# A change to a kernel

A Trainium2 kernel in raw Bass for eight cores. Each change is traced through the code before it is run; then its result is given, and at the end why.

## The inputs

From the reference program:

~~~python
kernel_name = 'mk_decoder_preln_d1_seqx_r8_67efe1'
~~~

The reference program's inputs, by name, type and shape, before any split over the cores:

~~~text
x: float32 [8, 256, 128]
ctx_1024: float32 [8, 256, 128]
mask_SxS2_ff0: float32 [256, 256]
L0_attn_qk_w: float32 [128, 256]
L0_attn_qk_b: float32 [256]
L0_attn_v_w: float32 [128, 128]
L0_attn_cproj_w: float32 [128, 128]
L0_attn_resid_gain: float32 [1, 16, 1, 1]
L0_attn_skip_gain: float32 [1, 16, 1, 1]
L0_attn_centre_gain: float32 [1, 16, 1, 1]
L0_xattn_qkv_base_w: float32 [384, 384]
L0_xattn_qkv_spline_w: float32 [384, 384, 8]
L0_xattn_qkv_scaler: float32 [384, 384]
L0_xattn_out_base_w: float32 [128, 128]
L0_xattn_out_spline_w: float32 [128, 128, 8]
L0_xattn_out_scaler: float32 [128, 128]
L0_ffn_w_gate: int32 [384, 128]
L0_ffn_w_up: int32 [384, 128]
L0_ffn_w_down: int32 [128, 384]
~~~

## The kernel

This version passes the check below. Parts that the changes do not touch are left out, as marked.

~~~python
from contextlib import ExitStack
import numpy as np
import concourse.bass as bass
from concourse import mybir
from concourse.alu_op_type import AluOpType as ALU
ACT = mybir.ActivationFunctionType
F32 = mybir.dt.float32
F32R = mybir.dt.float32r
BF16 = mybir.dt.bfloat16
I32 = mybir.dt.int32
AX = mybir.AxisListType
CORES, S, D, H = 8, 256, 128, 16
P = 128
NT = S // P
HD = D // H
HL = 4
HG = H // HL
FIRST_ADDED = 2
HALVES = 2
ROWS = P // HL
QROWS = 3 * HD
KROWS = QROWS + 2
NB = 8
KP = NB + 1
FT = 3
LEAST = -3.0e38
NEG = -1.0e30
EPS = 1e-5
H_GRID = 0.4
SCALE = 1.0 / float(np.sqrt(HD))
RSQRT_MAGIC = float(0x5F3759DF)
CUBIC = 3.0 / 8.0
RSQRT_SCALE = -0.5 * CUBIC**3
PLANE_ORDER = [k + n for k in range(NB // 2) for n in (0, NB // 2)]
def constants():
# ... lines 36 to 53 left out
    blocks = np.tile(np.repeat(np.eye(HG), P, axis=1), (2, 1))
# ... lines 55 to 70 left out
    def by_tile(a):
        a = np.tile(np.repeat(a, 2, axis=1).T, (H, 1)).reshape(P, NT, 1, P)
        return np.concatenate([a * SCALE, a], axis=2)
# ... lines 74 to 80 left out
COL, COLS, CAUSAL, SEL, ROPE, UNIFORM, BLOCKS = constants()
NCOL = COLS.shape[1]
class Event:
    def __init__(self, sem, per=1, unit=1):
        self.sem, self.per, self.unit = sem, per, unit
    def at(self, t, n=None):
        return (t * self.per + (self.per if n is None else n)) * self.unit
def build(nc, a, out):
    with ExitStack() as ctx:
        def sb(name, shape, dt=F32):
            return ctx.enter_context(nc.sbuf_tensor(name, shape, dt))
        def sem(name):
            return ctx.enter_context(nc.semaphore(name))
        def event(name, per=1, unit=1):
            return Event(sem(name), per, unit)
        def await_(eng, ev, t, n=None):
            eng.wait_ge(ev.sem, ev.at(t, n))
        banks = [ctx.enter_context(nc.psum_tensor(f"bank{n}", [P, 512], F32)) for n in range(8)]
# ... lines 99 to 101 left out
        def col(name):
            c = S + P + COL[name]
            return first[:, c:c + 1]
# ... lines 105 to 134 left out
        def kan_w(n, c):
            return spl[:, n, c] if c < NB else base[:, n]
# ... lines 137 to 158 left out
        def keep_clock(pe, n, bank):
            for _ in range(n):
                nc.tensor.matmul(bank[:], ident_b[:], causal_b[:, 0].unsqueeze(1).broadcast_to([P, HG, P]),
                                 start=True, stop=True, skip_group_check=True)
        def warm_up(pe, n, bank):
            for _ in range(n):
                nc.tensor.matmul(bank[:], idle_in[:, 0:P], idle_in[:], start=True, stop=True, skip_group_check=True)
        def keep_clock_beside(pe, n, bank, first_col):
            for _ in range(n):
                nc.tensor.matmul(bank[:, first_col:512], idle_in[:, 0:P], idle_in[:, first_col:512], start=False, stop=True, skip_group_check=True)
        class Norm:
# ... lines 170 to 179 left out
                def parts(t):
                    v = self.v[t]
                    return [v[:, 0:6], v[:, 6:8], v[:, 6:7], v[:, 7:8]] + [v[:, n:n + 1] for n in range(8, 15)]
# ... lines 183 to 221 left out
            def pe(self, pe, t):
                await_(pe, self.normed, t)
                nc.tensor.transpose(self.bank_of[t][:, 0:P], self.xn[t][:], ident).then_inc(self.turned.sem, 1)
            def act(self, act, t):
                await_(act, self.turned, t)
                nc.scalar.activation(self.xt[:, t], self.bank_of[t][:, 0:P], ACT.Copy, scale=RSQRT_SCALE).then_inc(self.out.sem, 1)
        probs = [sb(f"probs{n}", [P, NT * HG * P]) for n in range(2)]
        o_lane = [sb(f"o_lane{t}", [P, HL, P]) for t in range(NT)]
# ... lines 230 to 233 left out
        class Attention:
# ... lines 235 to 257 left out
            def turned(self, t, half):
                bank, c = self.turn_place[t][half]
                return bank[0:H // HALVES, c:c + P]
            def turn_max(self, t, half):
                heads = slice(half * H // HALVES, (half + 1) * H // HALVES)
                nc.tensor.transpose(self.turned(t, half), self.row_max[t][:, heads], ident).then_inc(self.m_turned.sem, 1)
            def act_split_max(self, act, t, half):
                await_(act, self.m_turned, t, half + 1)
                nc.scalar.activation(self.max_hi[t][half][:], self.turned(t, half), ACT.Copy, scale=self.sign).then_inc(self.m_hi.sem, 1)
            def dve_split_max(self, dve, t, half):
                await_(dve, self.m_hi, t, half + 1)
                nc.vector.scalar_tensor_tensor(out=self.max_lo[t][half][:], in0=self.turned(t, half), scalar=self.sign,
                                               in1=self.max_hi[t][half][:].bitcast(F32), op0=ALU.mult, op1=ALU.subtract).then_inc(self.m_lo.sem, 1)
            def sp_place_max(self, sp, t, half):
                lanes = P // HALVES
                for row, src, made in ((QROWS, self.max_hi[t][half], self.m_hi), (QROWS + 1, self.max_lo[t][half], self.m_lo)):
                    await_(sp, made, t, half + 1)
                    sp.dma_start(self.q_stack[half * lanes + row:(half + 1) * lanes:ROWS, t, :, :].bitcast(F32),
                                 src[:].bitcast(F32)).then_inc(self.m_placed[half].sem, 16)
            def turn_out(self, t):
                for lane in range(HL):
                    last = nc.tensor.transpose(self.out_banks[t][:, lane * P:(lane + 1) * P], self.o_lane[t][:, lane, :], ident)
                last.then_inc(self.o_turned.sem, 1)
            def dve_divide(self, dve, t):
                await_(dve, self.o_turned, t)
                o = self.out_banks[t][:].rearrange("p (l g r) -> p l g r", l=HL, g=HG)
                rsum = self.rsum[t][:].rearrange("p (l g) -> p l g", l=HL)
                nc.vector.reciprocal(rsum, o[:, :, :, HD]).then_inc(self.o_rsum.sem, 1)
                await_(dve, self.o_rsum, t)
                nc.vector.tensor_tensor(self.o_tok[t][:].rearrange("p (g l d) -> p l g d", g=HG, l=HL), o[:, :, :, 0:HD],
                                        rsum.unsqueeze(3).broadcast_to([P, HL, HG, HD]), ALU.mult).then_inc(self.o_norm.sem, 1)
            def pe_flip(self, pe, t):
                await_(pe, self.o_norm, t)
                nc.tensor.transpose(self.flip_banks[t][:, 0:P], self.o_tok[t][:], ident).then_inc(self.flipped.sem, 1)
            def act_flip_out(self, act, t):
                await_(act, self.flipped, t)
                nc.scalar.activation(self.o_feat[:, t], self.flip_banks[t][:, 0:P], ACT.Copy).then_inc(self.flipped_out.sem, 1)
        class SelfAttention(Attention):
            UNITS = [(0, 0, 0), (0, 1, 0), (1, 0, 1), (1, 0, 0), (1, 1, 1), (1, 1, 0)]
# ... lines 297 to 306 left out
            def max_blocks(self, t, part):
                ng = HG // (t + 1)
                return part * ng, ng
            def pe_max(self, pe, u):
                t, pair, part = self.maxed[u]
                g0, ng = self.max_blocks(t, part)
                n_keys = (t + 1) * P
                o = [bank[:].rearrange("p (g k) -> p g k", g=ng) for bank in self.max_banks[u % 2]]
                if u == 0 or self.maxed[u - 1][0] != t:
                    await_(pe, self.q_ready, t)
                    await_(pe, self.k_ready, t)
                if u >= 2:
                    pe.wait_ge(self.s_max.sem, 2 * (u - 1))
                elif u == 1:
                    await_(pe, self.q_ready, 1)
                for l in range(2):
                    nc.tensor.matmul(o[l][:, :, n_keys - P:n_keys], ident_b[:], causal_b[:, 0].unsqueeze(1).broadcast_to([P, ng, P]),
                                     start=True, stop=False, skip_group_check=True)
                for g in range(ng):
                    for l in range(2):
                        r = (2 * pair + l) * ROWS
                        last = nc.tensor.matmul(o[l][:, g, :].rearrange("p (t k) -> p t k", k=P), self.q_stack[r:r + QROWS, t, g0 + g, :],
                                                self.k_stack[r:r + QROWS, 0:t + 1, g0 + g, :], start=False, stop=(g == ng - 1), skip_group_check=True)
                        if g == ng - 1:
                            last.then_inc(self.s_ready.sem, 1)
            def dve_max(self, dve, u, l):
                t, pair, part = self.maxed[u]
                g0, ng = self.max_blocks(t, part)
                h = (2 * pair + l) * HG + g0
                dve.wait_ge(self.s_ready.sem, 2 * u + l + 1)
                o = self.max_banks[u % 2][l][:].rearrange("p (g k) -> p g k", g=ng)
                nc.vector.tensor_reduce(self.row_max[t][:, h:h + ng], o, AX.X, ALU.max, negate=True).then_inc(self.s_max.sem, 1)
            def pe_turn_max(self, pe, t, half):
                if t or half:
                    pe.wait_ge(self.m_lo.sem, t * HALVES + half)
                pe.wait_ge(self.s_max.sem, 2 * (2 if half else 1) if t == 0 else 2 * (6 if half else 4))
                self.turn_max(t, half)
            def bank_of(self, u, l):
                t, pair, kt = self.UNITS[u]
                return self.score_banks[t][0 if t == 0 or kt else 1][l]
            def probs_of(self, t, lane, kt):
                return self.probs[lane % 2][:, kt * HG * P:(kt + 1) * HG * P]
            def pe_masks(self, pe, u):
                t, pair, kt = self.UNITS[u]
                if t == 0 and pair:
                    await_(pe, self.e_done, 0)
                elif t and pair:
                    await_(pe, self.e_done, u - 2)
                elif t:
                    pe.wait_ge(self.s_max.sem, 10 if kt else 12)
                if kt == t:
                    for l in range(2):
                        nc.tensor.matmul(self.bank_of(u, l)[:].rearrange("p (g q) -> p g q", g=HG), ident_b[:],
                                         causal_b[:, 1].unsqueeze(1).broadcast_to([P, HG, P]), start=True, stop=False, skip_group_check=True)
            def pe_scores(self, pe, u):
                t, pair, kt = self.UNITS[u]
                await_(pe, self.m_placed[pair], t)
                for g in range(HG):
                    for l in range(2):
                        r = (2 * pair + l) * ROWS
                        o = self.bank_of(u, l)[:].rearrange("p (g q) -> p g q", g=HG)
                        last = nc.tensor.matmul(o[:, g, :], self.k_stack[r:r + KROWS, kt, g, :], self.q_stack[r:r + KROWS, t, g, :],
                                                start=(g == 0 and kt != t), stop=True, skip_group_check=True)
                        if g == HG - 1:
                            last.then_inc(self.e_ready.sem, 1)
            def act_exp(self, act, u):
                t, pair, kt = self.UNITS[u]
                done = {1: 1, 3: 3, 4: 5}.get(u, 0)
                for l in range(2):
                    await_(act, self.e_ready, u, l + 1)
                    if done or u == 5:
                        act.wait_ge(self.pv.sem, (done if u != 5 else 5) + l)
                    nc.scalar.activation(self.probs_of(t, 2 * pair + l, kt), self.bank_of(u, l)[:], ACT.Exp).then_inc(self.e_done.sem, 1)
            def pe_values(self, pe, t, pair):
                if pair == 0:
                    await_(pe, self.v_ready, t)
                await_(pe, self.e_done, (0 if t == 0 else 3) + pair * (t + 1))
                for l in range(2):
                    lane = 2 * pair + l
                    for kt in range(t + 1):
                        for g in range(HG):
                            last = nc.tensor.matmul(self.values_bank[g * ROWS:(g + 1) * ROWS, lane * P:(lane + 1) * P],
                                                    self.v_aug[:, kt, g * HL + lane, :],
                                                    self.probs_of(t, lane, kt).rearrange("p (g q) -> p g q", g=HG)[:, g, :],
                                                    start=(kt == 0), stop=(kt == t), tile_position=(0, g * ROWS), skip_group_check=True)
                    last.then_inc(self.pv.sem, 1)
            def act_values(self, act, t):
                act.wait_ge(self.pv.sem, HL * (t + 1))
                nc.scalar.activation(self.o_lane[t][:].rearrange("p l q -> p (l q)"), self.values_bank[:], ACT.Copy).then_inc(self.pv_out.sem, 1)
            def pe_turn_out(self, pe, t):
                await_(pe, self.pv_out, t)
                self.turn_out(t)
        class CrossAttention(Attention):
# ... lines 400 to 410 left out
            PARTS = 2
            def max_parts(self, lane):
                ng = HG // self.PARTS
                return [(lane * self.PARTS + n, n * ng, ng) for n in range(self.PARTS)]
            def pe_max(self, pe, t, lane, part=None, fill=0, bank=None):
                r = lane * ROWS
                for n, g0, ng in self.max_parts(lane) if part is None else [self.max_parts(lane)[part]]:
                    o = banks[n % 2][:].rearrange("p (g k) -> p g k", g=ng)
                    if lane == 0:
                        await_(pe, self.q_ready, n)
                        await_(pe, self.k_ready, n)
                    if n >= 2:
                        pe.wait_ge(self.s_max[t].sem, n - 1)
                    elif t:
                        pe.wait_ge(self.s_max[t - 1].sem, HL * self.PARTS - 1 + n)
                    for g in range(ng):
                        last = nc.tensor.matmul(o[:, g, :].rearrange("p (t k) -> p t k", k=P), self.q_stack[r:r + QROWS, t, g0 + g, :],
                                                self.k_stack[r:r + QROWS, 0:NT, g0 + g, :],
                                                start=(g == 0), stop=(g == ng - 1), skip_group_check=True)
                    last.then_inc(self.s_ready[t].sem, 1)
                    keep_clock(pe, fill, bank)
# ... lines 432 to 440 left out
            def pe_turn_max(self, pe, t, half):
                if half:
                    await_(pe, self.m_lo, t, half)
                pe.wait_ge(self.s_max[t].sem, HL * self.PARTS // HALVES * (half + 1))
                self.turn_max(t, half)
            def bank_of(self, lane, kt):
                return self.score_banks[(lane % 2) * NT + kt]
            def probs_of(self, lane, kt):
                return self.probs[lane % 2][:, kt * HG * P:(kt + 1) * HG * P]
            def pe_masks(self, pe, t, lane, key_tiles=range(NT), fill=0):
                free = t * HL + lane - 1
                if free >= 1:
                    pe.wait_ge(self.e_done.sem, free)
                warm_up(pe, fill, self.bank_of(lane, key_tiles[0]))
                for kt in key_tiles:
                    if self.added_by_dve(t, lane, kt):
                        continue
                    o = self.bank_of(lane, kt)[:].rearrange("p (g q) -> p g q", g=HG)
                    for half in range(2):
                        nc.tensor.matmul(o, ident_r[:], mask_k[:, half, kt, t * P:(t + 1) * P].unsqueeze(1).broadcast_to([P, HG, P]),
                                         start=(half == 0), stop=False, skip_group_check=True)
            def added_by_dve(self, t, lane, kt):
                return kt == NT - 1 and t * HL + lane >= FIRST_ADDED
            def pe_scores(self, pe, t, lane):
                await_(pe, self.m_placed[lane // (HL // HALVES)], t)
                for kt in reversed(range(NT)):
                    for g in range(HG):
                        for l in (lane, lane + 1):
                            r = l * ROWS
                            o = self.bank_of(l, kt)[:].rearrange("p (g q) -> p g q", g=HG)
                            added = self.added_by_dve(t, l, kt)
                            last = nc.tensor.matmul(o[:, g, :], self.k_stack[r:r + KROWS, kt, g, :], self.q_stack[r:r + KROWS, t, g, :],
                                                    start=(g == 0 and added), stop=True, skip_group_check=True)
                            if g == HG - 1 and added:
                                last.then_inc(self.unmasked.sem, 1)
                            if g == HG - 1 and kt == 0:
                                last.then_inc(self.e_ready.sem, 1)
            def dve_mask(self, dve, t, lane):
                n, kt = t * HL + lane - FIRST_ADDED, NT - 1
                await_(dve, self.unmasked, n)
                o = self.bank_of(lane, kt)[:].rearrange("p (g q) -> p g q", g=HG)
                nc.vector.tensor_tensor(o, o, mask_t[:, kt, t * P:(t + 1) * P].unsqueeze(1).broadcast_to([P, HG, P]), ALU.add).then_inc(self.mask_added.sem, 1)
            def act_exp(self, act, t, lane):
                n = t * HL + lane
                await_(act, self.e_ready, t, lane + 1)
                if n >= 2:
                    act.wait_ge(self.pv.sem, n - 1)
                for kt in range(NT):
                    if self.added_by_dve(t, lane, kt):
                        await_(act, self.mask_added, n - FIRST_ADDED)
                    last = nc.scalar.activation(self.probs_of(lane, kt), self.bank_of(lane, kt)[:], ACT.Exp)
                last.then_inc(self.e_done.sem, 1)
            def pe_values(self, pe, t, lane):
                n = t * HL + lane
                if lane == 0:
                    await_(pe, self.v_ready, NT - 1)
                await_(pe, self.e_done, t, lane + 1)
                if n:
                    pe.wait_ge(self.pv_out.sem, n)
                for kt in range(NT):
                    for g in range(HG):
                        last = nc.tensor.matmul(banks[6][g * ROWS:(g + 1) * ROWS, 0:P], self.v_aug[:, kt, g * HL + lane, :],
                                                self.probs_of(lane, kt).rearrange("p (g q) -> p g q", g=HG)[:, g, :],
                                                start=(kt == 0), stop=(kt == NT - 1), tile_position=(0, g * ROWS),
                                                skip_group_check=True)
                last.then_inc(self.pv.sem, 1)
            def act_values(self, act, t, lane):
                await_(act, self.pv, t, lane + 1)
                nc.scalar.activation(self.o_lane[t][:, lane, :], banks[6][:, 0:P], ACT.Copy).then_inc(self.pv_out.sem, 1)
            def pe_turn_out(self, pe, t):
                await_(pe, self.pv_out, t)
                self.turn_out(t)
        class Splines:
            def __init__(self, name, source, ready, groups, squares, shared=False, temps=None, planes=None):
                self.source, self.ready_in = source, ready
                self.groups, self.per = groups, 4 // groups
# ... lines 517 to 529 left out
            def at(self, i):
                return slice(i * self.per, (i + 1) * self.per)
            def act_tanh(self, act, t):
                act.wait_ge(*self.ready_in(t))
                nc.scalar.activation(self.planes[t][:, NB], self.source(t), ACT.Tanh, scale=0.5).then_inc(self.tanh_out.sem, 1)
            def act_fold(self, act, t, i):
                act.wait_ge(*self.ready_in(t))
                for k in range(4)[self.at(i)]:
                    last = nc.scalar.activation(self.u[t][:, k], self.source(t), ACT.Abs, bias=col(f"fold{k}"), scale=1.0 / H_GRID)
                last.then_inc(self.folded.sem, 1)
            def act_distance(self, act, t, i):
                u = self.u[t][:, self.at(i)]
                await_(act, self.folded, t, i + 1)
                nc.scalar.activation(u, u, ACT.Abs, bias=col("minus2")).then_inc(self.distance.sem, 1)
            def act_clip(self, act, t, i):
                u = self.u[t][:, self.at(i)]
                await_(act, self.distance, t, i + 1)
                for buf, reach in ((self.far, "plus2"), (self.near, "plus1")):
                    nc.scalar.activation(buf[t][:, self.at(i)], u, ACT.Relu, bias=col(reach), scale=-1.0).then_inc(self.clipped.sem, 1)
            def act_square(self, act, t, i):
                for n, buf in enumerate((self.far, self.near)):
                    await_(act, self.clipped, t, 2 * i + n + 1)
                    nc.scalar.activation(self.squares(t, i)[n], buf[t][:, self.at(i)], ACT.Square).then_inc(self.squared.sem, 1)
            def dve_silu(self, dve, t):
                await_(dve, self.tanh_out, t)
                nc.vector.scalar_tensor_tensor(out=self.planes[t][:, NB], in0=self.planes[t][:, NB], scalar=1.0, in1=self.source(t),
                                               op0=ALU.add, op1=ALU.mult).then_inc(self.silu.sem, 1)
            def dve_cubes(self, dve, t, i):
                far, near = self.far[t][:, self.at(i)], self.near[t][:, self.at(i)]
                far2, near2 = self.squares(t, i)
                await_(dve, self.squared, t, 2 * i + (2 if self.shared else 1))
                nc.vector.scalar_tensor_tensor(out=far, in0=far2, scalar=1.0 / 6.0, in1=far, op0=ALU.mult, op1=ALU.mult).then_inc(self.cubed.sem, 1)
                await_(dve, self.squared, t, 2 * i + 2)
                nc.vector.scalar_tensor_tensor(out=near2, in0=near2, scalar=4.0 / 6.0, in1=near, op0=ALU.mult, op1=ALU.mult).then_inc(self.cubed.sem, 1)
# ... lines 564 to 573 left out
            def pe_wait(self, pe, t, n):
                if n < NB:
                    await_(pe, self.masked, t, n + 1)
                else:
                    await_(pe, self.silu, t)
        norm1 = Norm("norm1", [banks[6], banks[7]])
        norm2 = Norm("norm2", [banks[0], banks[1]])
        norm3 = Norm("norm3", [banks[7], banks[5]])
        self_att = SelfAttention("self", [banks[0:2], banks[2:4]], [[banks[6:8]], [banks[0:2], banks[2:4]]], banks[5],
                                 [[(banks[4], (t * HALVES + half) * P) for half in range(HALVES)] for t in range(NT)],
                                 [banks[5], banks[1]], [banks[5], banks[1]])
        cross = CrossAttention("cross", banks[2:6], [[(banks[6 + t], half * P) for half in range(HALVES)] for t in range(NT)],
                               [banks[7], banks[2]], [banks[7], banks[3]])
        def in_banks(far2, near2):
            return lambda t, i: (far2[:].rearrange("p (k q) -> p k q", k=4), near2[:].rearrange("p (k q) -> p k q", k=4))
        def beside(bank):
            halves = [bank_[:].rearrange("p (n k q) -> p n k q", n=2, k=2) for bank_ in bank]
            return lambda t, i: (halves[i][:, 0], halves[i][:, 1])
        def in_planes(planes):
            return lambda t, i: (planes[t][:, 2 * i:2 * i + 2], planes[t][:, 4 + 2 * i:6 + 2 * i])
# ... lines 594 to 613 left out
        qk = sb("qk", [P, NT, 2 * P])
# ... lines 615 to 621 left out
        cos_done = event("cos_done")
        roped = event("roped")
        hi_done = event("hi_done")
        lo_done = event("lo_done")
        stacked = event("stacked", 2)
        kan_bank = [banks[4], banks[5]]
        kan_v = [banks[4][:, 2 * P:3 * P], banks[2][:, 0:P]]
        kan_v_done = event("kan_v_done")
        def shares_bank(t):
            return t == 0
        rot_bank = [banks[3], banks[3]]
        cross_stack_bank = [[banks[6], banks[7]], [banks[0], banks[1]]]
        def half_blocks(half):
            return slice(half * HG // 2, (half + 1) * HG // 2)
        def by_block(bank):
            return bank[:].rearrange("p (g t q) -> p t g q", g=HG // 2, t=NT)
        out_done = event("out_done")
        x3_added = event("x3_added")
# ... lines 640 to 650 left out
        with nc.Block() as block:
# ... lines 652 to 659 left out
                def load_splines(r, c):
                    sp.dma_start(spl[:, r, c * 4:c * 4 + 4].rearrange("p c o -> p (c o)"), a["spline"][:, r, c]).then_inc(ld_spl[r][c], 16)
# ... lines 662 to 683 left out
            def _(pool):
                for att in (self_att, cross):
                    nc.gpsimd.memset(att.v_aug[:], 0.0).then_inc(ones_set, 1)
                pool.wait_ge(ones_set, 2)
                for att in (self_att, cross):
                    nc.gpsimd.memset(att.v_aug[:, :, :, HD:HD + 1], 1.0).then_inc(ones_set, 1)
                pool.wait_ge(ld["first"], 16)
                pool.wait_ge(ld["bias"], 16)
# ... lines 692 to 699 left out
                def scale(r, c, dst, done):
                    pool.wait_ge(ld_spl[r][c // 4], 16)
                    nc.gpsimd.tensor_tensor(dst, spl[:, r, c], scaler[:, r], ALU.mult).then_inc(done, 1)
# ... lines 703 to 732 left out
            def _(act):
                def bias_high():
                    act.wait_ge(ld["first"], 16)
                    act.wait_ge(ld["bias"], 16)
                    nc.scalar.activation(bias_hl[:], bias, ACT.Copy, scale=col("bias_round")[0:2 * HG]).then_inc(bias_rounded, 1)
                    nc.scalar.activation(blocks_r[:], blocks, ACT.Copy).then_inc(blocks_cast, 1)
                def round_stack(s, t):
                    await_(act, projected, t, s + 1)
                    nc.scalar.activation(hi_scaled[s][t].rearrange("p g q -> p (g q)"), stack_bank[s][t][:], ACT.Copy,
                                         scale=col(("q_round", "k_round")[s])).then_inc(rounded.sem, 1)
                def values_out(t):
                    act.wait_ge(ones_set, 4)
                    await_(act, v_done, t)
                    nc.scalar.activation(self_att.v_aug[:, t, :, 0:HD], v_bank[t][:, 0:D].rearrange("p (h d) -> p h d", d=HD),
                                         ACT.Copy).then_inc(self_att.v_ready.sem, 1)
                def extra_to_sbuf():
                    await_(act, extra, 0)
                    nc.scalar.activation(extra_t[:].rearrange("p t q -> p (t q)"), extra_bank[:, 0:NT * P], ACT.Copy).then_inc(extra_out.sem, 1)
                def qk_to_sbuf(t):
                    await_(act, kan_done, t)
                    if shares_bank(t):
                        await_(act, kan_v_done, t)
                    nc.scalar.activation(qk[:, t], kan_bank[t][:, 0:2 * P], ACT.Copy).then_inc(kan_out.sem, 1)
                def v_to_sbuf(t):
                    await_(act, kan_v_done, t)
                    nc.scalar.activation(cross.v_aug[:, t, :, 0:HD], kan_v[t].rearrange("p (h d) -> p h d", d=HD), ACT.Copy).then_inc(cross.v_ready.sem, 1)
                def high(t):
                    await_(act, roped, t)
                    nc.scalar.activation(qk_hi[:, t], qk[:, t], ACT.Copy).then_inc(hi_done.sem, 1)
                def q_stack_out(half):
                    await_(act, stacked, half, 2)
                    nc.scalar.activation(cross.q_stack[:, :, half_blocks(half), :], by_block(cross_stack_bank[0][half]), ACT.Copy).then_inc(cross.q_ready.sem, 1)
                def load_splines(r, c):
                    act.dma_start(spl[:, r, c * 4:c * 4 + 4].rearrange("p c o -> p (c o)"), a["spline"][:, r, c]).then_inc(ld_spl[r][c], 16)
                def bring_silu():
                    nc.scalar.activation(silu_table[:], col("minus2"), ACT.Silu)
                def gate(t):
                    await_(act, gate_done, t)
                    nc.scalar.activation(h[t].rearrange("p f q -> p (f q)"), gate_bank[t][:, 0:FT * P], ACT.Silu).then_inc(silu_done.sem, 1)
# ... lines 772 to 794 left out
                self_att.act_exp(act, 1)
                await_(act, self_att.e_done, 1)
                ctx_kan.act_square(act, 0, 0)
                self_att.act_values(act, 0)
# ... lines 799 to 801 left out
                self_att.act_exp(act, 2)
                self_att.act_flip_out(act, 0)
                self_att.act_exp(act, 3)
                ctx_kan.act_clip(act, 1, 0)
                self_att.act_exp(act, 4)
                self_att.act_exp(act, 5)
                norm2.act(act, 0)
                act.wait_ge(ctx_kan.masked.sem, NB)
                ctx_kan.act_square(act, 1, 0)
                self_att.act_values(act, 1)
                ctx_kan.act_tanh(act, 1)
                x_kan.act_fold(act, 0, 0)
                self_att.act_flip_out(act, 1)
                x_kan.act_fold(act, 0, 1)
                for i in range(2):
                    x_kan.act_distance(act, 0, i)
# ... lines 818 to 828 left out
                for i in range(2):
                    x_kan.act_clip(act, 1, i)
                for i in range(2):
                    act.wait_ge(x_kan.masked.sem, 4 * (i + 1))
                    x_kan.act_square(act, 1, i)
                x_kan.act_tanh(act, 1)
                qk_to_sbuf(0)
                v_to_sbuf(0)
                high(0)
                qk_to_sbuf(1)
                high(1)
                v_to_sbuf(1)
                for half in range(2):
                    q_stack_out(half)
                for half in range(HALVES):
                    cross.act_split_max(act, 0, half)
                cross.act_exp(act, 0, 0)
                cross.act_exp(act, 0, 1)
                cross.act_values(act, 0, 0)
                cross.act_split_max(act, 1, 0)
                cross.act_exp(act, 0, 2)
                cross.act_values(act, 0, 1)
# ... lines 851 to 885 left out
            def _(pe):
                def bias_stack(s, t):
                    pe.wait_ge(bias_split, 1)
                    pe.wait_ge(blocks_cast, 1)
                    nc.tensor.matmul(stack_bank[s][t][:], bias_hl[:, s * P:(s + 1) * P], blocks_r[:],
                                     start=True, stop=False, skip_group_check=True)
# ... lines 892 to 899 left out
                def values(t):
                    pe.wait_ge(small_w, 1)
                    nc.tensor.matmul(v_bank[t][:, 0:2 * D], norm1.xt[:, t], wv2[:].rearrange("p n d -> p (n d)"), start=True, stop=True).then_inc(v_done.sem, 1)
                def extras():
                    pe.wait_ge(ld["uniform"], 16)
# ... lines 905 to 913 left out
                def project_out(t):
                    await_(pe, self_att.flipped_out, t)
                    nc.tensor.matmul(proj_bank[t][:, 0:D], extra_t[:, t], w_proj, start=True, stop=False)
                    nc.tensor.matmul(proj_bank[t][:, 0:D], self_att.o_feat[:, t], w_proj, start=False, stop=True).then_inc(self_proj.sem, 1)
                def kan(source, w, t, steps, qk=True, v=True):
                    o = kan_bank[t]
                    for i in steps:
                        c = source.order[i]
                        source.pe_wait(pe, t, i)
                        pe.wait_ge(kan_w_ready[w], i + 1)
                        begin = source is ctx_kan and i == 0
                        end = source is x_kan and i == NB
                        if qk:
                            for n in range(2):
                                last = nc.tensor.matmul(o[:, n * P:(n + 1) * P], kan_w(w, c)[:, n * D:(n + 1) * D], source.planes[t][:, c],
                                                        start=(begin and n == 0), stop=False, skip_group_check=True)
                            if end:
                                last.then_inc(kan_done.sem, 1)
                        if v:
                            last = nc.tensor.matmul(kan_v[t], source.planes[t][:, c], kan_w(w, c)[:, 2 * D:3 * D],
                                                    start=(begin and not shares_bank(t)), stop=False, skip_group_check=True)
                            if end:
                                last.then_inc(kan_v_done.sem, 1)
                def ctx_products(t, steps, **parts):
                    if t == 0 and steps[0] == 0:
                        await_(pe, self_att.m_lo, NT - 1)
                    elif t and steps[0] == 0:
                        await_(pe, self_att.pv_out, NT - 1)
                    kan(ctx_kan, 1, t, steps, **parts)
                def x_products(t, steps, **parts):
                    kan(x_kan, 0, t, steps, **parts)
                def rotate(t):
                    pe.wait_ge(ld["rope"], 16)
                    await_(pe, kan_out, t)
                    if t:
                        await_(pe, sin_done, t - 1)
                    nc.tensor.matmul(rot_bank[t][:, 0:2 * P], rope_rot, qk[:, t], start=True, stop=True).then_inc(rotated.sem, 1)
                def stack(half):
                    pe.wait_ge(sel_ready, 1 + HG)
                    await_(pe, hi_done, NT - 1)
                    await_(pe, lo_done, NT - 1)
                    for s in (1, 0):
                        for n, g in enumerate(range(HG)[half_blocks(half)]):
                            o = cross_stack_bank[s][half][:, n * S:(n + 1) * S].rearrange("p (t q) -> p t q", t=NT)
                            nc.tensor.matmul(o, sel_r[:, 2 * s, g, :], qk_hi[:, :, s * P:(s + 1) * P], start=True, stop=False)
                            last = nc.tensor.matmul(o, sel_r[:, 2 * s + 1, g, :], qk_lo[:, :, s * P:(s + 1) * P], start=False, stop=True)
                        last.then_inc(stacked.sem, 1)
                def output(t, steps):
                    pe.wait_ge(out_w_ready, NB + 1)
                    for i in steps:
# ... lines 964 to 977 left out
                def down(t):
                    await_(pe, h_done, t)
                    for f in range(FT):
                        last = nc.tensor.matmul(down_bank[t][:, 0:D], h[t][:, f, :], ffn_w[:, 2, f * P:(f + 1) * P],
                                                start=(f == 0), stop=(f == FT - 1))
                    last.then_inc(down_done.sem, 1)
                pe.wait_ge(idle_set, 1)
                warm_up(pe, 14, banks[0])
                for t in range(NT):
                    for s in range(2):
                        bias_stack(s, t)
                pe.wait_ge(ld["first"], 16)
                for t in range(NT):
                    norm1.pe(pe, t)
                warm_up(pe, 2, banks[0])
                for t in range(NT):
                    project(t)
                pe.wait_ge(cast, 1)
# ... lines 996 to 1015 left out
                self_att.pe_masks(pe, 2)
                self_att.pe_values(pe, 0, 1)
                self_att.pe_scores(pe, 2)
                self_att.pe_masks(pe, 3)
                self_att.pe_scores(pe, 3)
                self_att.pe_turn_out(pe, 0)
                self_att.pe_flip(pe, 0)
                project_out(0)
                self_att.pe_masks(pe, 4)
                self_att.pe_scores(pe, 4)
                self_att.pe_masks(pe, 5)
                self_att.pe_scores(pe, 5)
                ctx_products(0, range(0, 1))
                await_(pe, x2_added, 0)
                self_att.pe_values(pe, 1, 0)
                self_att.pe_values(pe, 1, 1)
                ctx_products(0, range(1, 2))
                await_(pe, self_att.e_done, 5)
                norm2.pe(pe, 0)
                self_att.pe_turn_out(pe, 1)
                ctx_products(0, range(2, 4))
                self_att.pe_flip(pe, 1)
                project_out(1)
                ctx_products(0, range(4, 7))
                await_(pe, x2_added, 1)
                norm2.pe(pe, 1)
                ctx_products(0, range(7, 9))
                ctx_products(1, range(0, 9))
                x_products(0, range(0, 9))
                x_products(1, range(0, 4), v=False)
                rotate(0)
                x_products(1, range(4, 9), v=False)
                rotate(1)
                x_products(1, range(0, 9), qk=False)
                keep_clock(pe, 2, banks[0])
                for half in range(2):
                    stack(half)
                pe.wait_ge(ld["mask_q"], 16)
                pe.wait_ge(mask_ready, 2)
                await_(pe, cos_done, NT - 1)
                cross.pe_max(pe, 0, 0, 0)
                cross.pe_masks(pe, 0, 1, [0])
                cross.pe_max(pe, 0, 0, 1)
                cross.pe_masks(pe, 0, 1, [1])
                for part in range(2):
                    cross.pe_max(pe, 0, 1, part)
                    cross.pe_masks(pe, 0, 0, [part])
                await_(pe, cross.v_ready, NT - 1)
                cross.pe_max(pe, 0, 2, 0, fill=2, bank=banks[7])
                cross.pe_turn_max(pe, 0, 0)
                cross.pe_max(pe, 0, 2, 1, fill=2, bank=banks[7])
                cross.pe_max(pe, 0, 3, fill=2, bank=banks[7])
                cross.pe_max(pe, 1, 0, 0, fill=2, bank=banks[7])
                cross.pe_turn_max(pe, 0, 1)
                cross.pe_max(pe, 1, 0, 1, fill=2, bank=banks[7])
                cross.pe_max(pe, 1, 1, 0)
                keep_clock(pe, 1, banks[7])
                cross.pe_scores(pe, 0, 0)
                cross.pe_max(pe, 1, 1, 1)
                keep_clock(pe, 1, banks[7])
                await_(pe, cross.m_lo, 0)
                cross.pe_max(pe, 1, 2, 0)
                keep_clock(pe, 1, banks[7])
                cross.pe_values(pe, 0, 0)
                cross.pe_masks(pe, 0, 2, fill=2)
                cross.pe_turn_max(pe, 1, 0)
                cross.pe_max(pe, 1, 2, 1)
                cross.pe_values(pe, 0, 1)
                cross.pe_masks(pe, 0, 3, fill=2)
# ... lines 1085 to 1092 left out
                cross.pe_scores(pe, 1, 0)
                await_(pe, cross.m_lo, 1)
                cross.pe_turn_out(pe, 0)
                cross.pe_values(pe, 1, 0)
# ... lines 1097 to 1129 left out
            def _(dve):
                def value_weights():
                    dve.wait_ge(ld["attn"], 16)
                    for n, dst in ((0, wv2[:, 0]), (1, wv2[:, 1]), (2, wv_skip[:])):
                        last = nc.vector.tensor_tensor(dst.rearrange("p (h d) -> p h d", d=HD), vw.rearrange("p (h d) -> p h d", d=HD),
                                                       gains[:, n, :].unsqueeze(2).broadcast_to([P, H, HD]), ALU.mult)
                    last.then_inc(small_w, 1)
# ... lines 1137 to 1144 left out
                def centre(t):
                    await_(dve, self_att.v_ready, t)
                    nc.vector.tensor_copy(v_centre[:, t], v_bank[t][:, D:2 * D]).then_inc(centre_out.sem, 1)
                def residual(t, done, bank, added):
                    await_(dve, done, t)
                    nc.vector.tensor_tensor(x[:, t], x[:, t], bank[:, 0:D], ALU.add).then_inc(added.sem, 1)
                    await_(dve, added, t)
                def rope(t):
                    dve.wait_ge(ld["rope"], 16)
                    await_(dve, kan_out, t)
                    if shares_bank(t):
                        await_(dve, cross.v_ready, t)
                    nc.vector.tensor_tensor(qk_cos[:, t], kan_bank[t][:, 0:2 * P], cos[:, t], ALU.mult).then_inc(cos_done.sem, 1)
                    await_(dve, rotated, t)
                    nc.vector.tensor_tensor(qk[:, t], rot_bank[t][:, 0:2 * P], sin[:, t], ALU.mult).then_inc(sin_done.sem, 1)
                    await_(dve, cos_done, t)
                    await_(dve, sin_done, t)
                    nc.vector.tensor_tensor(qk[:, t], qk[:, t], qk_cos[:, t], ALU.add).then_inc(roped.sem, 1)
                def low(t):
                    await_(dve, hi_done, t)
                    nc.vector.tensor_tensor(qk_lo[:, t], qk[:, t], qk_hi[:, t].bitcast(F32), ALU.subtract).then_inc(lo_done.sem, 1)
                def k_stack_out(half):
                    await_(dve, stacked, half, 1)
                    nc.vector.tensor_scalar(cross.k_stack[:, :, half_blocks(half), :], by_block(cross_stack_bank[1][half]), col("max_rows"), None,
                                            ALU.add).then_inc(cross.k_ready.sem, 1)
                def gated(t):
                    await_(dve, silu_done, t)
                    await_(dve, up_done, t)
                    nc.vector.tensor_tensor(h[t].rearrange("p f q -> p (f q)"), h[t].rearrange("p f q -> p (f q)"), up_bank[t][:, 0:FT * P],
                                            ALU.mult).then_inc(h_done.sem, 1)
# ... lines 1175 to 1265 left out
def laid_out(inputs, core):
    i = {n: np.asarray(v) for n, v in inputs.items()}
    def heads(w):
        return w.reshape(H, 3, HD, *w.shape[1:]).swapaxes(0, 1).reshape(w.shape)
    def stacked(w, parts_of_ones):
        w = w.reshape(*w.shape[:-1], 2, HG, HL, 1, HD)
        o = np.zeros((*w.shape[:-2], ROWS), w.dtype)
        o[..., 0:QROWS] = np.repeat(w, 3, axis=-2).reshape(*w.shape[:-2], QROWS)
        if parts_of_ones:
            o[..., 1, :, :, QROWS:KROWS] = 1
        return o.reshape(*w.shape[:-5], 2 * HG * P)
    def tiles(m):
        return m.reshape(NT, P, -1).transpose(1, 0, 2).reshape(P, -1)
    def pieces(w):
        w = np.moveaxis(w, 0, -1)
        return np.moveaxis(w.reshape(-1, P, *w.shape[1:]), 0, 1)
    x = i["x"][core]
    gains = [np.tile(i[f"L0_attn_{n}_gain"].reshape(1, H), (P, 1)) for n in ("resid", "centre", "skip")]
# ... lines 1284 to 1288 left out
    arrays = {
        "first": np.concatenate([tiles(x), np.eye(P, dtype=np.float32), COLS], axis=1),
        "bias": np.concatenate([np.tile(stacked(i["L0_attn_qk_b"], True).reshape(2, HG, P).swapaxes(0, 1).reshape(HG, 2 * P), (2, 1)), BLOCKS], axis=1),
# ... lines 1292 to 1302 left out
def kernel(**inputs):
# ... lines 1304 to 1307 left out
    aps = {n: nc.dram_tensor(f"in_{n}", v.shape, mybir.dt.from_np(v.dtype), kind="ExternalInput").ap() for n, v in arrays[0].items()}
    out = nc.dram_tensor("out_tokens", (NT, P, D), F32, kind="ExternalOutput").ap()
# ... lines 1310 to 1313 left out
~~~

## The check

Each version is built for the chip and then run in the instruction-level simulator with its race detector on. The run must end, and the outputs must be finite and agree with the reference within bounds. A version can fail by a data race, a semaphore race, a deadlock, NaN or inf, wrong values, a read of memory that it has not written, or a refusal by the build. The simulator fills memory that was never written with NaN and refuses most reads of bytes that still belong to an earlier tile.

## Change 1, to the kernel above

~~~diff
--- before.py
+++ after.py
@@ -493,7 +493,7 @@
             def pe_values(self, pe, t, lane):
                 n = t * HL + lane
                 if lane == 0:
-                    await_(pe, self.v_ready, NT - 1)
+                    await_(pe, self.v_ready, 0)
                 await_(pe, self.e_done, t, lane + 1)
                 if n:
                     pe.wait_ge(self.pv_out.sem, n)
@@ -582,7 +582,7 @@
         self_att = SelfAttention("self", [banks[0:2], banks[2:4]], [[banks[6:8]], [banks[0:2], banks[2:4]]], banks[5],
                                  [[(banks[4], (t * HALVES + half) * P) for half in range(HALVES)] for t in range(NT)],
                                  [banks[5], banks[1]], [banks[5], banks[1]])
-        cross = CrossAttention("cross", banks[2:6], [[(banks[6 + t], half * P) for half in range(HALVES)] for t in range(NT)],
+        cross = CrossAttention("cross", banks[2:6], [[(banks[7], (t * HALVES + half) * P) for half in range(HALVES)] for t in range(NT)],
                                [banks[7], banks[2]], [banks[7], banks[3]])
         def in_banks(far2, near2):
             return lambda t, i: (far2[:].rearrange("p (k q) -> p k q", k=4), near2[:].rearrange("p (k q) -> p k q", k=4))
@@ -625,12 +625,10 @@
         lo_done = event("lo_done")
         stacked = event("stacked", 2)
         kan_bank = [banks[4], banks[5]]
-        kan_v = [banks[4][:, 2 * P:3 * P], banks[2][:, 0:P]]
+        kan_v = [banks[6][:, t * P:(t + 1) * P] for t in range(NT)]
         kan_v_done = event("kan_v_done")
-        def shares_bank(t):
-            return t == 0
         rot_bank = [banks[3], banks[3]]
-        cross_stack_bank = [[banks[6], banks[7]], [banks[0], banks[1]]]
+        cross_stack_bank = [[banks[2], banks[3]], [banks[0], banks[1]]]
         def half_blocks(half):
             return slice(half * HG // 2, (half + 1) * HG // 2)
         def by_block(bank):
@@ -750,12 +748,12 @@
                     nc.scalar.activation(extra_t[:].rearrange("p t q -> p (t q)"), extra_bank[:, 0:NT * P], ACT.Copy).then_inc(extra_out.sem, 1)
                 def qk_to_sbuf(t):
                     await_(act, kan_done, t)
-                    if shares_bank(t):
-                        await_(act, kan_v_done, t)
                     nc.scalar.activation(qk[:, t], kan_bank[t][:, 0:2 * P], ACT.Copy).then_inc(kan_out.sem, 1)
-                def v_to_sbuf(t):
-                    await_(act, kan_v_done, t)
-                    nc.scalar.activation(cross.v_aug[:, t, :, 0:HD], kan_v[t].rearrange("p (h d) -> p h d", d=HD), ACT.Copy).then_inc(cross.v_ready.sem, 1)
+                def v_to_sbuf():
+                    await_(act, kan_v_done, NT - 1)
+                    for t in range(NT):
+                        last = nc.scalar.activation(cross.v_aug[:, t, :, 0:HD], kan_v[t].rearrange("p (h d) -> p h d", d=HD), ACT.Copy)
+                    last.then_inc(cross.v_ready.sem, 1)
                 def high(t):
                     await_(act, roped, t)
                     nc.scalar.activation(qk_hi[:, t], qk[:, t], ACT.Copy).then_inc(hi_done.sem, 1)
@@ -805,9 +803,9 @@
                 ctx_kan.act_clip(act, 1, 0)
                 self_att.act_exp(act, 4)
                 self_att.act_exp(act, 5)
-                norm2.act(act, 0)
                 act.wait_ge(ctx_kan.masked.sem, NB)
                 ctx_kan.act_square(act, 1, 0)
+                norm2.act(act, 0)
                 self_att.act_values(act, 1)
                 ctx_kan.act_tanh(act, 1)
                 x_kan.act_fold(act, 0, 0)
@@ -832,16 +830,14 @@
                     act.wait_ge(x_kan.masked.sem, 4 * (i + 1))
                     x_kan.act_square(act, 1, i)
                 x_kan.act_tanh(act, 1)
-                qk_to_sbuf(0)
-                v_to_sbuf(0)
-                high(0)
-                qk_to_sbuf(1)
-                high(1)
-                v_to_sbuf(1)
+                for t in range(NT):
+                    qk_to_sbuf(t)
+                    high(t)
                 for half in range(2):
                     q_stack_out(half)
-                for half in range(HALVES):
-                    cross.act_split_max(act, 0, half)
+                cross.act_split_max(act, 0, 0)
+                v_to_sbuf()
+                cross.act_split_max(act, 0, 1)
                 cross.act_exp(act, 0, 0)
                 cross.act_exp(act, 0, 1)
                 cross.act_values(act, 0, 0)
@@ -931,14 +927,12 @@
                                 last.then_inc(kan_done.sem, 1)
                         if v:
                             last = nc.tensor.matmul(kan_v[t], source.planes[t][:, c], kan_w(w, c)[:, 2 * D:3 * D],
-                                                    start=(begin and not shares_bank(t)), stop=False, skip_group_check=True)
+                                                    start=begin, stop=False, skip_group_check=True)
                             if end:
                                 last.then_inc(kan_v_done.sem, 1)
                 def ctx_products(t, steps, **parts):
-                    if t == 0 and steps[0] == 0:
-                        await_(pe, self_att.m_lo, NT - 1)
-                    elif t and steps[0] == 0:
-                        await_(pe, self_att.pv_out, NT - 1)
+                    if parts.get("qk", True) and steps[0] == 0:
+                        await_(pe, *((self_att.m_lo, NT - 1), (self_att.pv_out, NT - 1))[t])
                     kan(ctx_kan, 1, t, steps, **parts)
                 def x_products(t, steps, **parts):
                     kan(x_kan, 0, t, steps, **parts)
@@ -986,6 +980,7 @@
                 for t in range(NT):
                     for s in range(2):
                         bias_stack(s, t)
+                warm_up(pe, 2, banks[0])
                 pe.wait_ge(ld["first"], 16)
                 for t in range(NT):
                     norm1.pe(pe, t)
@@ -1019,35 +1014,43 @@
                 self_att.pe_masks(pe, 3)
                 self_att.pe_scores(pe, 3)
                 self_att.pe_turn_out(pe, 0)
+                await_(pe, self_att.m_lo, NT - 1)
+                warm_up(pe, 4, banks[4])
                 self_att.pe_flip(pe, 0)
+                warm_up(pe, 3, banks[4])
                 project_out(0)
                 self_att.pe_masks(pe, 4)
                 self_att.pe_scores(pe, 4)
                 self_att.pe_masks(pe, 5)
                 self_att.pe_scores(pe, 5)
-                ctx_products(0, range(0, 1))
+                warm_up(pe, 4, banks[4])
+                ctx_products(0, range(0, 1), v=False)
                 await_(pe, x2_added, 0)
                 self_att.pe_values(pe, 1, 0)
+                await_(pe, self_att.e_done, 4)
+                norm2.pe(pe, 0)
                 self_att.pe_values(pe, 1, 1)
-                ctx_products(0, range(1, 2))
+                ctx_products(0, range(1, 2), v=False)
                 await_(pe, self_att.e_done, 5)
-                norm2.pe(pe, 0)
+                warm_up(pe, 4, banks[2])
                 self_att.pe_turn_out(pe, 1)
-                ctx_products(0, range(2, 4))
+                ctx_products(0, range(2, 4), v=False)
+                warm_up(pe, 2, banks[2])
                 self_att.pe_flip(pe, 1)
+                warm_up(pe, 3, banks[2])
                 project_out(1)
-                ctx_products(0, range(4, 7))
+                ctx_products(0, range(4, 7), v=False)
+                warm_up(pe, 6, banks[2])
                 await_(pe, x2_added, 1)
                 norm2.pe(pe, 1)
-                ctx_products(0, range(7, 9))
-                ctx_products(1, range(0, 9))
-                x_products(0, range(0, 9))
+                ctx_products(0, range(7, 9), v=False)
+                ctx_products(1, range(0, 9), v=False)
+                x_products(0, range(0, 9), v=False)
                 x_products(1, range(0, 4), v=False)
                 rotate(0)
                 x_products(1, range(4, 9), v=False)
                 rotate(1)
-                x_products(1, range(0, 9), qk=False)
-                keep_clock(pe, 2, banks[0])
+                ctx_products(0, range(0, 9), qk=False)
                 for half in range(2):
                     stack(half)
                 pe.wait_ge(ld["mask_q"], 16)
@@ -1057,19 +1060,25 @@
                 cross.pe_masks(pe, 0, 1, [0])
                 cross.pe_max(pe, 0, 0, 1)
                 cross.pe_masks(pe, 0, 1, [1])
+                x_products(0, range(0, 5), qk=False)
                 for part in range(2):
                     cross.pe_max(pe, 0, 1, part)
                     cross.pe_masks(pe, 0, 0, [part])
-                await_(pe, cross.v_ready, NT - 1)
-                cross.pe_max(pe, 0, 2, 0, fill=2, bank=banks[7])
+                x_products(0, range(5, 9), qk=False)
+                cross.pe_max(pe, 0, 2, 0)
                 cross.pe_turn_max(pe, 0, 0)
-                cross.pe_max(pe, 0, 2, 1, fill=2, bank=banks[7])
-                cross.pe_max(pe, 0, 3, fill=2, bank=banks[7])
-                cross.pe_max(pe, 1, 0, 0, fill=2, bank=banks[7])
+                ctx_products(1, range(0, 5), qk=False)
+                cross.pe_max(pe, 0, 2, 1)
+                ctx_products(1, range(5, 9), qk=False)
+                cross.pe_max(pe, 0, 3, 0)
+                x_products(1, range(0, 5), qk=False)
+                cross.pe_max(pe, 0, 3, 1)
+                x_products(1, range(5, 9), qk=False)
+                cross.pe_max(pe, 1, 0, 0)
                 cross.pe_turn_max(pe, 0, 1)
-                cross.pe_max(pe, 1, 0, 1, fill=2, bank=banks[7])
+                cross.pe_max(pe, 1, 0, 1)
                 cross.pe_max(pe, 1, 1, 0)
-                keep_clock(pe, 1, banks[7])
+                keep_clock(pe, 2, banks[7])
                 cross.pe_scores(pe, 0, 0)
                 cross.pe_max(pe, 1, 1, 1)
                 keep_clock(pe, 1, banks[7])
@@ -1152,8 +1161,6 @@
                 def rope(t):
                     dve.wait_ge(ld["rope"], 16)
                     await_(dve, kan_out, t)
-                    if shares_bank(t):
-                        await_(dve, cross.v_ready, t)
                     nc.vector.tensor_tensor(qk_cos[:, t], kan_bank[t][:, 0:2 * P], cos[:, t], ALU.mult).then_inc(cos_done.sem, 1)
                     await_(dve, rotated, t)
                     nc.vector.tensor_tensor(qk[:, t], rot_bank[t][:, 0:2 * P], sin[:, t], ALU.mult).then_inc(sin_done.sem, 1)
~~~

### Trace

1. Hunks in order.
 - Cross `pe_values` waits `v_ready` at 0 instead of `NT - 1`.
 - Cross `turn_place` moves from banks 6/7 to bank 7, four 128-column slices.
 - `kan_v` moves to bank 6 columns 0:128 and 128:256; `shares_bank` goes; the q stack banks become 2 and 3.
 - `qk_to_sbuf` loses its wait; `v_to_sbuf` becomes one call with one increment.
 - ACT: `norm2.act(0)` moves behind `act_square(1, 0)`; `v_to_sbuf()` goes between the two cross max splits.
 - `kan` uses `start=begin`; `ctx_products` waits only when qk is on.
 - PE: warm-ups in banks 0, 4, 2; `norm2.pe(0)` moves; v products move among the `pe_max` calls; bank 7 fills go, but `keep_clock(pe, 2, banks[7])` and a later one in bank 7 stay.
 - DVE `rope` loses a wait.

2. v counts. `kan_v_done` rises at x_kan, i=8: to 1 after `x_products(0, range(5, 9), qk=False)`, to 2 after the t=1 call. `v_to_sbuf` waits `NT - 1`, value 2. Both ACT copies run, and the last increments `v_ready` to 1, which `await_(pe, self.v_ready, 0)` meets. The Trainium skill (PSUM page) gives ScalarE a strict FIFO. The `pe_values` write to bank 6 comes behind both reads.

3. Does the second start in bank 6 destroy t=0? ctx t=0, i=0 clears the bank's bits and writes columns 0:128. Steps 1..8 and x steps 0..8 add. Only then does `ctx_products(1, range(0, 5), qk=False)` clear bits again. By the Trainium skill (PSUM page), bits are cleared, not data. The t=0 sum is finished and keeps its bytes. The t=1 group then accumulates undisturbed through i=8.

4. Are bank 6's older tenants gone? Self unit 0 scores were read by ACT before `e_done` 5, which PE awaited. Spline squares, if they lie here, are consumed before `masked`; the x t=1 qk steps wait for those masks before the first v matmul. The q stack no longer uses the bank. Closed. Whether planes alias anything is in omitted lines.

5. qk without the shared wait. Bank 4 now holds only qk for t=0, and bank 5 for t=1. `kan_done` follows the last qk matmul, so ACT and then DVE (`kan_out`) read without a PE writer. For n=1, `start=False` finds bits cleared by n=0 and overwrites. The skipped wait for `qk=False` comes after the qk calls that made it.

6. q stack in banks 2 and 3. `stack` waits `lo_done` at 1, which follows `roped` and the DVE read of `rot_bank`. Bank 2's self unit 5 was covered by `e_done` 5. Cross `pe_masks(0, 1, [0])` writes score bank index 2, bank 4. `[1]` writes bank 5. Lane 0 masks write banks 2 and 3 after `pe_max(0, 0, 1)`, which waited `q_ready` for n=1, value 2, so both q copies have been read out.

7. `norm2.pe(0)` writes bank 0. Unit 4 is (1,1,1), in banks 0 and 1; `e_done` at 4 is 10 with two increments a unit, so both exps are over. `act_exp(4)` needs `pv` 5 and 6, from `pe_values(1, 0)`, issued earlier. `act_exp(5)` also needs only 5 and 6. No cycle shows. The later `norm2.act(0)` finds bank 0 untouched, because `turn_out(1)` writes bank 1.

8. Warm-ups. Bank 0 after `bias_stack` matches the existing bank 0 warm-up before `project`, which the same biases survive. Bank 4 is preceded by `await_(pe, self_att.m_lo, NT - 1)`, after both readers of the turned maxima. Does that stall? ACT's printed tail has no max split from `act_exp(2)` on, and `turn_out(0)` is already issued. Bank 2 is used only after `e_done` 5. `proj_bank` is omitted; the `x2_added` 0 wait before the bank 5 writes fits bank 5 for t=0. No finding.

9. Bank 7 turns. `turn_max(0, 0)` writes columns 0:128; `turn_max(0, 1)` first waits `m_lo` 1, then writes 128:256. ACT reads that slice in `act_split_max(act, 0, 1)`, and DVE reads it again in `dve_split_max` before `m_lo` 2. `turn_max(1, 0)` has no `m_lo` wait of its own, but PE's `await_(pe, cross.m_lo, 0)` stands before it. That pair is ordered.

10. Is the clock filler ordered? After `turn_max(0, 1)` PE issues `pe_max(1, 0, 1)`, `pe_max(1, 1, 0)`, then `keep_clock(pe, 2, banks[7])`. `keep_clock` writes `[P, HG, P]`, all 512 columns, with `start=True`, over the slice just turned. Waits between:
 - `pe_max(1, 0, 1)`: `s_max[0]` at 8, already needed by the turn.
 - `pe_max(1, 1, 0)`: n=2, so `s_max[1]` at 1, the first t=1 reduction.
 Neither waits for `m_hi` or `m_lo`. The first t=1 reduction depends on `pe_max(1, 0, 0)`, issued before the turn, so its data do not imply that the split is finished.

11. Could DVE program order close it? Only if `dve_split_max(0, 1)` precedes the first t=1 `dve_max`. That order is in the omitted `dve` and is not guessed. A DVE that follows PE issue order would reduce first. The second filler, after `pe_max(1, 1, 1)`, has `s_max[1]` at 2 and `m_placed[0]` for t=0, which covers half 0 only. The printed `await_(pe, cross.m_lo, 0)` comes after both fillers. In the old layout t=0 turns lay in bank 6, so bank 7 fillers could not meet them.

12. If unordered, PE writes bank 7 while ACT or DVE reads it. The Trainium skill (PSUM page) says two engines in one bank and quadrant collide; besides, the bytes themselves are overwritten.

13. Weighing: counts, v accumulation, stack banks and the norm move all close. The exposed access is `keep_clock(pe, 2, banks[7])` against the readers of `turned(0, 1)`, with no printed wait between. Only an unseen DVE order could save it. The forecast is a PSUM race, held with moderate confidence.

Verdict before the run: it fails with a data race (chance of passing: 45 in 100).

### Result

The version failed with a data race.

~~~text
PsumBankConflict: PSUM bank conflict (core 0): PE WRITE(bank7) and the earlier Activation READ(bank7) both use PSUM bank 7, partitions 0-31, and nothing orders them: the earlier instruction is Activation instruction #98 and engine PE is only synchronized with Activation instructions through #95.
Prior Instruction I-415 : ACT Activation wait:S[cross_m_turned]>=2 out=[dt.float32r@max_hi0_1_set:[[128, 8], [1, 128]]] in=[dt.float32@bank7_set+128:[[512, 8], [1, 128]], 0, -1, 0] func=ActivationFunctionType.Copy  update:S[cross_m_hi]++1
Current Instruction I-1189 :  PE Matmult out=[dt.float32@bank7_set:[[512, 128], [1, 512]]] in=[dt.bfloat16@causal_b_set:[[256, 128], [0, 4], [1, 128]], dt.bfloat16@ident_b_set:[[128, 128], [1, 128]]] start_tensor_calc=True stop_tensor_calc=True tile_size=(128, 128) tile_position=(0, 0) 
~~~

## Trying a fix

Step 10 found this fault: I-1189 is the first bank 7 filler and I-415 is ACT's half 1 split, #98, beyond #95. The printed lines leave open whether the later filler after `pe_max(1, 1, 1)` has the same gap; both can use bank 6 once `v_ready` confirms its copies.

~~~diff
--- before.py
+++ after.py
@@ -1079,8 +1079,9 @@
                 cross.pe_max(pe, 1, 0, 1)
                 cross.pe_max(pe, 1, 1, 0)
-                keep_clock(pe, 2, banks[7])
+                await_(pe, cross.v_ready, 0)
+                keep_clock(pe, 2, banks[6])
                 cross.pe_scores(pe, 0, 0)
                 cross.pe_max(pe, 1, 1, 1)
-                keep_clock(pe, 1, banks[7])
+                keep_clock(pe, 1, banks[6])
                 await_(pe, cross.m_lo, 0)
                 cross.pe_max(pe, 1, 2, 0)
~~~

Both fillers leave bank 7 to the split's readers. The wait for `v_ready` at 1 covers both ACT copies from bank 6, and their products are already issued, so it adds no cycle through DVE. `pe_values(0, 0)` later starts its columns afresh. The third filler already follows `m_lo` at 2. The remaining risk is a later conflict or an outdated `v_ready` count in a left-out line, which the first fault may hide. Chance of passing: 85 in 100.

The patched version passed the check.

The run confirms that the first two fillers are clear of the turned maxima and that the new wait closes no cycle; on a chip the patched version was not run. It cures the fault and keeps all three fillers. It gives up some freedom: PE now waits for both v copies before the first filler and `pe_scores(pe, 0, 0)`. Waiting for `m_lo` earlier is another place, but rests on unseen DVE order.

## Why change 1 failed

The rule is one of banks: accesses by two different engines among PE, ACT and DVE to one bank in one 32-partition quadrant must be ordered, whichever bytes they touch. Here the bytes overlap as well. The Trainium skill's PSUM page agrees: a TensorE write meeting a ScalarE read raises PSUM_COLLISION and can corrupt the read. A chip is exposed to harm (not run). Before the change, `banks[6 + t]` kept the t=0 turns in bank 6, away from these fillers.

The trace in hindsight. The forecast was right, by the real cause. Step 10 decided it, with both `s_max` counts correct. Step 1 is false in "a later one in bank 7 stay": two later `keep_clock(pe, 1, banks[7])` calls stay, three bank 7 calls in all. The first of the three does not simply stay either: the diff raises its count from 1 to 2. Step 10's list of waits leaves out `q_ready` and `k_ready` in `pe_max(1, 0, 1)`, both met earlier, so its conclusion holds.

Step 11 left the DVE order open. The failing run settles it: had `s_max[1]` at 1 followed `dve_split_max` for (0, 1), PE would have been synchronized through that split's ACT input, because the DVE split waits for `m_hi` at 2. Step 8 rested partly on omitted ACT lines and on the omitted `proj_bank`, step 4 on omitted plane placement. The patched version keeps those placements and passed the check. No second fault was named.

To carry over. When a PSUM tenant moves to another bank, list every other access to the new bank, filler matmuls included. For each later PE write, find the wait that covers the tenant's last ACT and DVE reads; for the tenant's own write, find the wait that covers the earlier ACT and DVE accesses to that bank.
